# Per-buffer store and load semaphores for the double-buffered attention bias

A Trainium2 kernel in raw Bass, reviewed for correctness before it was run.

## The reference

~~~python
import numpy as np
import jax
import jax.numpy as jnp
def _softmax(x, axis=-1):
    return jax.nn.softmax(x, axis=axis)
def _gelu(x):
    return jax.nn.gelu(x, approximate=True)
def _silu(x):
    return jax.nn.silu(x)
def _sigmoid(x):
    return jax.nn.sigmoid(x)
def _layernorm(x, axis=-1, eps=1e-05):
    m = jnp.mean(x, axis=axis, keepdims=True)
    v = jnp.var(x, axis=axis, keepdims=True)
    return (x - m) / jnp.sqrt(v + eps)
def _scatter_add(tgt, idx, src, axis=0):
    return tgt.at[idx].add(src)
def _segment_sum(src, seg, n):
    return jax.ops.segment_sum(src, seg, n)
kernel_name = 'mk_adj_preln_d1_adj_r2_fc2140'
def setup_inputs(seed: int=0):
    np.random.seed(seed)
    _w = jnp.asarray
    def _rec_inputs():
        import jax
        import jax.numpy as jnp
        _gk = jax.random.key(seed)
        x = -0.000929 + 1 * jax.random.normal(jax.random.fold_in(_gk, 1), (2048, 256), jnp.float32)
        _a = jax.random.bernoulli(jax.random.fold_in(_gk, 2), 0.0078125, (2048, 2048))
        _af = _a.astype(jnp.float32)
        _af = _af * jax.random.uniform(jax.random.fold_in(_gk, 3), (2048, 2048), jnp.float32, 0.05, 5.22011)
        adj = _af
        return (x, adj)
    x, adj = _rec_inputs()
    def _L0_gnn_setup():
        import jax, jax.numpy as jnp
        import numpy as np
        N = 1024
        HID = 256
        H = 8
        key = jax.random.key(seed)
        ks = jax.random.split(key, 8)
        x = jax.random.normal(ks[0], (N, HID), dtype=jnp.float32)
        sp = jax.random.normal(ks[1], (N, N), dtype=jnp.float32)
        zero_mask = jax.random.uniform(ks[2], (N, N)) < 0.2
        spatial_encoding = jnp.where(zero_mask, 0.0, sp)
        edge_encoding = jax.random.normal(ks[3], (N, N), dtype=jnp.float32)
        s = 1.0 / np.sqrt(HID)
        Wq = jax.random.normal(ks[4], (HID, HID * H), dtype=jnp.float32) * s
        Wk = jax.random.normal(ks[5], (HID, HID * H), dtype=jnp.float32) * s
        Wv = jax.random.normal(ks[6], (HID, HID * H), dtype=jnp.float32) * s
        Wout = jax.random.normal(ks[7], (HID * H, HID), dtype=jnp.float32) * (1.0 / np.sqrt(HID * H))
        return {'x': x, 'spatial_encoding': spatial_encoding, 'edge_encoding': edge_encoding, 'Wq': Wq, 'Wk': Wk, 'Wv': Wv, 'Wout': Wout}
    _L0_gnn_all = _L0_gnn_setup()
    _L0_gnn_in = {k: v for k, v in _L0_gnn_all.items() if k in ('Wq', 'Wk', 'Wv', 'Wout')}
    del _L0_gnn_all
    return {'x': x, 'adj': adj, 'L0_gnn_Wq': _L0_gnn_in['Wq'], 'L0_gnn_Wk': _L0_gnn_in['Wk'], 'L0_gnn_Wv': _L0_gnn_in['Wv'], 'L0_gnn_Wout': _L0_gnn_in['Wout']}
def reference(x, adj, L0_gnn_Wq, L0_gnn_Wk, L0_gnn_Wv, L0_gnn_Wout):
    import jax
    import jax.numpy as jnp
    def _L0_gnn_ref(x, spatial_encoding, edge_encoding, Wq, Wk, Wv, Wout):
        import jax, jax.numpy as jnp
        import numpy as np
        N = 1024
        HID = 256
        H = 8
        n, d = x.shape
        h = Wq.shape[1] // d
        scale = d ** (-0.5)
        q = (x @ Wq).reshape(h, n, d)
        k = (x @ Wk).reshape(h, n, d)
        v = (x @ Wv).reshape(h, n, d)
        a = jnp.einsum('hnd,hmd->hnm', q, k) * scale
        a = a + spatial_encoding + edge_encoding
        mask = spatial_encoding == 0.0
        a = jnp.where(mask, -1000000.0, a)
        a = jax.nn.softmax(a, axis=-1)
        a = jnp.where(mask, 0.0, a)
        out = jnp.einsum('hnm,hmd->hnd', a, v)
        out = out.transpose(1, 0, 2).reshape(n, h * d)
        return out @ Wout
    h = jnp.maximum(_layernorm(x, axis=-1), 0.0)
    x = x + _L0_gnn_ref(h, adj, adj, L0_gnn_Wq, L0_gnn_Wk, L0_gnn_Wv, L0_gnn_Wout)
    return x
_drawn_inputs = setup_inputs
def setup_inputs(seed=0):
    import zlib
    import numpy as np
    out = dict(_drawn_inputs(seed))
    spreads = {}
    factors = {}
    for name, (base, spread) in spreads.items():
        noise = np.random.default_rng([zlib.crc32(name.encode()), seed]).standard_normal(out[name].shape)
        drawn = base * np.exp(spread * noise) if base else spread * noise
        out[name] = jnp.asarray(drawn.astype(out[name].dtype))
    for name, factor in factors.items():
        out[name] = (out[name] * factor).astype(out[name].dtype)
    return out
~~~

## The kernel before

This version failed with a semaphore race:

~~~text
SemaphoreRace: Activation (I-2157) waits for semaphore $135 bias_stored >= 16, which can be met by Pool (I-154) (incremented it to 16) and also by Pool (I-162) (incremented it to 32): on hardware the wait may pass after either.
~~~

~~~python
import concourse.bass as bass
from concourse import mybir
from contextlib import ExitStack
def preln_graph_attention(nc, x, adj, wq, wk, wv, wout, out):
    f32, f16, bf16, i32 = mybir.dt.float32, mybir.dt.float16, mybir.dt.bfloat16, mybir.dt.int32
    ALU = mybir.AluOpType
    ACT = mybir.ActivationFunctionType
    AX = mybir.AxisListType
    RED = bass.bass_isa.ReduceOp
    ds = bass.ds
    P = 128
    N, D = x.shape
    H = wq.shape[1] // D
    R = N // H
    KC = D // P
    T = N // P
    CP = H // 2
    BANK = 512
    HALF = N // 2
    XT_GROUPS = KC * N // BANK
    TG = T // 4
    UNITS = 4 * KC * CP
    USES = UNITS + 4 * T
    MASKED = -3.0e38
    REF_MASK = -1.0e6
    P_SCALE = 32768.0
    EPS = 1e-5
    SCALE_INV = float(D) ** 0.5
    adj_t = adj.rearrange("(u r c) m -> c u r m", u=2, c=H)
    x_t = x.rearrange("(u r c) d -> u r c d", u=2, c=H)
    out_t = out.rearrange("(u r c) d -> c u r d", u=2, c=H)
    bias_dram = nc.dram_tensor("bias_dram", [T, P, N], f32, kind="Internal").ap()
    bias_dram_cu = bias_dram.rearrange("(c u) p m -> c u p m", u=2)
    ctx = ExitStack()
    with ctx:
        def sb(name, shape, dt):
            return ctx.enter_context(nc.sbuf_tensor(name, shape, dt))
        def sem(name):
            return ctx.enter_context(nc.semaphore(name))
        w_hi = [sb(f"w{n}_hi", [P, KC, H * D], f16) for n in "qkv"]
        w_lo = [sb(f"w{n}_lo", [P, KC, H * D], f16) for n in "qkv"]
        wo_hi = sb("wo_hi", [P, T, D], f16)
        wo_lo = sb("wo_lo", [P, T, D], f16)
        xT_hi = sb("xT_hi", [P, KC, N], f16)
        xT_lo = sb("xT_lo", [P, KC, N], f16)
        qT = sb("qT", [P, 2, KC, N], f16)
        kT_f = sb("kT", [P, KC * N], f32)
        kT = kT_f.bitcast(f16)[:, :].rearrange("p (s k n) -> p s k n", s=2, k=KC)
        x_nat = kT_f[:, :].rearrange("p (t d) -> p t d", d=D)
        vw_f = sb("vw", [P, T * D], f32)
        vw = vw_f.bitcast(f16)[:, :].rearrange("p (t s d) -> p t s d", s=2, d=D)
        vT = sb("vT", [P, 2, 2, KC, BANK], f16)
        y = sb("y", [P, T, D], f32)
        a = sb("a", [P, 2, N], f32)
        bias = sb("bias", [P, 2, N], f32)
        pt_raw = sb("pt_raw", [P, 2 * N], f32)
        pT = pt_raw.bitcast(f16)[:, 0:2 * N].rearrange("p (s t n) -> p s t n", s=2, n=P)
        raw = pt_raw[:, N:2 * N]
        mask = sb("mask", [P, N], bf16)
        ident = sb("ident", [P, P], f32)
        stats = sb("stats", [P, T, 6], f32)
        mv = sb("mv", [P, T, 2], f32)
        var_e = sb("var_e", [P, T], f32)
        std = sb("std", [P, T], f32)
        rstd = sb("rstd", [P, T], f32)
        newton = sb("newton", [P, T], f32)
        wmax = sb("wmax", [P, 4], f32)
        wall = sb("wall", [P, 4], f32)
        wscale = sb("wscale", [P, 4], f32)
        s_score = sb("s_score", [P, 1], f32)
        s_bias = sb("s_bias", [P, 1], f32)
        kappa = sb("kappa", [P, 1], f32)
        neg_kappa = sb("neg_kappa", [P, 1], f32)
        floor0 = sb("floor0", [P, 1], f32)
        s_out = sb("s_out", [P, 1], f32)
        s_out_inv = sb("s_out_inv", [P, 1], f32)
        ref_mask = sb("ref_mask", [P, 1], f32)
        n_masked = sb("n_masked", [P, T], f32)
        floor_a = sb("floor_a", [P, T], f32)
        floor = sb("floor", [P, T], f32)
        half_max = sb("half_max", [P, 2, 2], f32)
        row_max = sb("row_max", [P, 2], f32)
        shift = sb("shift", [P, 2], f32)
        row_sum = sb("row_sum", [P, 2], f32)
        mask_exp = sb("mask_exp", [P, 2], f32)
        denom = sb("denom", [P, 2], f32)
        rdenom = sb("rdenom", [P, 2], f32)
        stage = [vw_f[:, :], a[:, :, :].rearrange("p u n -> p (u n)"),
                 bias[:, :, :].rearrange("p u n -> p (u n)"), pt_raw[:, :]]
        split_hi = [w[:, :, :].rearrange("p k n -> p (k n)") for w in w_hi] + [wo_hi[:, :, :].rearrange("p t d -> p (t d)")]
        split_lo = [w[:, :, :].rearrange("p k n -> p (k n)") for w in w_lo] + [wo_lo[:, :, :].rearrange("p t d -> p (t d)")]
        work = ctx.enter_context(nc.psum_tensor("work", [P, 4, BANK], f32))
        turn = ctx.enter_context(nc.psum_tensor("turn", [P, 2, BANK], f32))
        yps = ctx.enter_context(nc.psum_tensor("yps", [P, 2, BANK], f32))
        x_loaded = sem("x_loaded")
        w_loaded = [sem(f"w_loaded{n}") for n in "qkvo"]
        xres_loaded = sem("xres_loaded")
        ident_set = sem("ident_set")
        wmax_ready = sem("wmax_ready")
        wall_ready = sem("wall_ready")
        wscale_ready = sem("wscale_ready")
        w_hi_ready = sem("w_hi_ready")
        w_split = sem("w_split")
        small = sem("small")
        var_ready = sem("var_ready")
        std_ready = sem("std_ready")
        x_normed = sem("x_normed")
        bank_filled = sem("bank_filled")
        bank_free = sem("bank_free")
        unit_hi = sem("unit_hi")
        turned = sem("turned")
        turn_hi = sem("turn_hi")
        turn_free = sem("turn_free")
        shift_ready = sem("shift_ready")
        bias_used = sem("bias_used")
        p_ready = sem("p_ready")
        denom_ready = sem("denom_ready")
        y_filled = sem("y_filled")
        y_free = sem("y_free")
        y_chain = sem("y_chain")
        y_final = sem("y_final")
        raw_loaded = sem("raw_loaded")
        mask_made = sem("mask_made")
        adj_scaled = sem("adj_scaled")
        bias_made = sem("bias_made")
        floor_made = sem("floor_made")
        bias_stored = sem("bias_stored")
        bias_loaded = sem("bias_loaded")
        out_stored = sem("out_stored")
        VF = [("V", 0), ("V", 1), ("F", 0), ("V", 2), ("F", 1), ("V", 3), ("F", 2), ("F", 3)]
        QK_UNITS = 2 * KC * CP
        block = ctx.enter_context(nc.Block())
        @block.sync
        def _(sp):
            sp.dma_start(x_nat, x.rearrange("(t p) d -> p t d", p=P)).then_inc(x_loaded, 16)
            for n, w in enumerate((wq, wk, wv)):
                sp.dma_start(stage[n].rearrange("p (k n) -> p k n", k=KC),
                             w.rearrange("(k p) n -> p k n", p=P)).then_inc(w_loaded[n], 16)
            sp.dma_start(stage[3].rearrange("p (t d) -> p t d", d=D),
                         wout.rearrange("(t p) d -> p t d", p=P)).then_inc(w_loaded[3], 16)
            for u in range(2):
                sp.dma_start(y[:, u:T:2, :], x_t[u]).then_inc(xres_loaded, 16)
            sp.wait_ge(w_split, 4)
            sp.dma_start(raw, adj_t[0, 0]).then_inc(raw_loaded, 16)
            sp.wait_ge(mask_made, 1)
            sp.wait_ge(adj_scaled, 1)
            sp.dma_start(raw, adj_t[0, 1]).then_inc(raw_loaded, 16)
            with sp.Fori(1, T // 2) as i:
                for u in range(2):
                    sp.wait_ge(mask_made, 2 * i + u)
                    sp.wait_ge(adj_scaled, 2 * i + u)
                    sp.dma_start(raw, adj_t[ds(i, 1), u].rearrange("o r m -> (o r) m")).then_inc(raw_loaded, 16)
            sp.wait_ge(bias_stored, 16 * T)
            with sp.Fori(1, H) as h:
                with sp.Fori(0, T // 2) as i:
                    for u in range(2):
                        sp.wait_ge(bias_used, T * h + 2 * i + u - 1)
                        sp.dma_start(bias[:, u, :], bias_dram_cu[ds(i, 1), u].rearrange("o p m -> (o p) m")
                                     ).then_inc(bias_loaded, 16)
        @block.gpsimd
        def _(pool):
            pool.memset(ident[:, :], 0.0).then_inc(ident_set, 1)
            pool.memset(ref_mask[:, :], REF_MASK).then_inc(ident_set, 1)
            pool.wait_ge(ident_set, 2)
            pool.affine_select(out=ident[:, :], in_=ident[:, :], compare_op=ALU.not_equal, fill=1.0, base=0,
                               pattern=[[-1, P]], channel_multiplier=1).then_inc(ident_set, 1)
            for n in range(4):
                pool.wait_ge(wmax_ready, n + 1)
                pool.partition_all_reduce(wall[:, n:n + 1], wmax[:, n:n + 1], P, RED.max).then_inc(wall_ready, 1)
            with pool.Fori(0, T // 2) as i:
                for u in range(2):
                    pool.wait_ge(bias_made, 2 * i + u + 1)
                    pool.dma_start(bias_dram_cu[ds(i, 1), u].rearrange("o p m -> (o p) m"),
                                   bias[:, u, :]).then_inc(bias_stored, 16)
            pool.wait_ge(bias_stored, 16 * T)
        @block.tensor
        def _(pe):
            pe.wait_ge(ident_set, 3)
            for q in range(N // BANK):
                for k in range(KC):
                    n = KC * q + k
                    pe.wait_ge(x_normed, 4 * q + 4)
                    pe.wait_ge(turn_free, n + 1)
                    for j in range(4):
                        last = pe.transpose(turn[:, n % 2, P * j:P * j + P], x_nat[:, 4 * q + j, P * k:P * k + P],
                                            ident[:, :])
                    last.then_inc(turned, 1)
            def project(bank, w, d0, x0):
                for cc in range(2):
                    o = work[:, bank, R * cc:R * cc + R]
                    for k in range(KC):
                        hi = w_hi[w][:, k, ds(d0 + D * cc, P)]
                        lo = w_lo[w][:, k, ds(d0 + D * cc, P)]
                        pe.matmul(o, hi, xT_hi[:, k, ds(x0, R)], start=(k == 0), stop=False)
                        pe.matmul(o, hi, xT_lo[:, k, ds(x0, R)], start=False, stop=False)
                        last = pe.matmul(o, lo, xT_hi[:, k, ds(x0, R)], start=False, stop=(k == KC - 1))
                last.then_inc(bank_filled, 1)
            def fold(bank, slot, pair, w0):
                for m in range(2):
                    o = work[:, bank, D * m:D * m + D]
                    c0 = P * (2 * pair + m)
                    for k in range(KC):
                        hi = vT[:, slot, 0, k, c0:c0 + P]
                        lo = vT[:, slot, 1, k, c0:c0 + P]
                        whi = wo_hi[:, ds(w0 + k, 1), :].rearrange("p o d -> p (o d)")
                        wlo = wo_lo[:, ds(w0 + k, 1), :].rearrange("p o d -> p (o d)")
                        pe.matmul(o, hi, whi, start=(k == 0), stop=False)
                        pe.matmul(o, hi, wlo, start=False, stop=False)
                        last = pe.matmul(o, lo, whi, start=False, stop=(k == KC - 1))
                last.then_inc(bank_filled, 1)
            def scores(h, t, half):
                use = USES * h + UNITS + 4 * t + 2 * half
                pe.wait_ge(bank_free, use + 2)
                for b in range(2):
                    o = work[:, 2 * half + b, :]
                    cols = slice(HALF * half + BANK * b, HALF * half + BANK * b + BANK)
                    for k in range(KC):
                        hi, lo = qT[:, 0, k, ds(P * t, P)], qT[:, 1, k, ds(P * t, P)]
                        pe.matmul(o, hi, kT[:, 0, k, cols], start=(k == 0), stop=False)
                        pe.matmul(o, hi, kT[:, 1, k, cols], start=False, stop=False)
                        last = pe.matmul(o, lo, kT[:, 0, k, cols], start=False, stop=(k == KC - 1))
                    last.then_inc(bank_filled, 1)
            def transposes(h, t, u, j0):
                g = T * h + t
                if j0 == 0:
                    pe.wait_ge(p_ready, g + 1)
                for j in range(j0, j0 + 2):
                    pe.wait_ge(turn_free, XT_GROUPS + TG * g + j + 1)
                    for b in range(4):
                        last = pe.transpose(turn[:, j % 2, P * b:P * b + P],
                                            a[:, u, BANK * j + P * b:BANK * j + P * b + P], ident[:, :])
                    last.then_inc(turned, 1)
            def apply(h, t, u):
                g = T * h + t
                pe.wait_ge(y_free, g + 1)
                for j in range(TG):
                    pe.wait_ge(turn_free, XT_GROUPS + TG * g + j + 3)
                    for m in range(4 * j, 4 * j + 4):
                        pe.matmul(yps[:, u, :], pT[:, 0, m, :], vw[:, m, :, :].rearrange("p s d -> p (s d)"),
                                  start=(m == 0), stop=False)
                        last = pe.matmul(yps[:, u, D:2 * D], pT[:, 1, m, :], vw[:, m, 0, :],
                                         start=False, stop=(m == T - 1))
                last.then_inc(y_filled, 1)
            def head(h):
                base = USES * h
                with pe.Fori(0, CP) as cp:
                    for w in range(2):
                        for dc in range(KC):
                            n = KC * w + dc
                            pe.wait_ge(bank_free, base + 4 * cp + n + 1)
                            project(n, w, 2 * D * cp + P * dc, R * h)
                use = base + QK_UNITS
                pos = {}
                for n, (kind, cp) in enumerate(VF):
                    pos[kind, cp] = 2 * n
                    for s in range(2):
                        i = 2 * n + s
                        pe.wait_ge(bank_free, use + i + 1)
                        if kind == "F":
                            pe.wait_ge(bank_free, use + pos["V", cp] + 2 + 4)
                        if kind == "V":
                            project(i % 4, 2, 2 * D * cp + P * s, R * h)
                        else:
                            fold(i % 4, cp % 2, s, KC * h)
                scores(h, 0, 0)
                scores(h, 0, 1)
                with pe.Fori(0, T // 2 - 1) as i:
                    for u in range(2):
                        tile_step(h, 2 * i + u, u)
                tile_step(h, T - 2, 0)
                transposes(h, T - 1, 1, 0)
                transposes(h, T - 1, 1, 2)
                apply(h, T - 1, 1)
            def tile_step(h, t, u):
                scores(h, t + 1, 0)
                transposes(h, t, u, 0)
                scores(h, t + 1, 1)
                transposes(h, t, u, 2)
                apply(h, t, u)
            pe.wait_ge(w_split, 4)
            pe.wait_ge(turn_free, XT_GROUPS + 2)
            head(0)
            with pe.Fori(1, H) as h:
                head(h)
        @block.scalar
        def _(act):
            act.wait_ge(var_ready, 1)
            act.activation(std[:, :], var_e[:, :], ACT.Sqrt).then_inc(std_ready, 1)
            for n in range(4):
                act.wait_ge(wscale_ready, n + 1)
                act.activation(split_hi[n], stage[n], ACT.Copy, scale=wscale[:, n:n + 1]).then_inc(w_hi_ready, 1)
                if n == 0:
                    for g in range(XT_GROUPS):
                        q, k = g // KC, g % KC
                        act.wait_ge(turned, g + 1)
                        act.activation(xT_hi[:, k, BANK * q:BANK * q + BANK], turn[:, g % 2, :], ACT.Relu
                                       ).then_inc(turn_hi, 1)
            def bias_tile(t, u):
                act.wait_ge(raw_loaded, 16 * (t + 1))
                if not isinstance(t, int):
                    act.wait_ge(bias_stored, 16 * (t - 1))
                    act.wait_ge(bias_used, t - 1)
                act.activation(bias[:, u, :].rearrange("p (c r) -> p c r", c=H),
                               raw.rearrange("p (r c) -> p c r", c=H), ACT.Copy,
                               scale=s_bias[:, 0:1]).then_inc(adj_scaled, 1)
            def unit(use, n, dst, bank, scale):
                act.wait_ge(bank_filled, use + 1)
                act.activation(dst, bank, ACT.Copy, scale=scale).then_inc(unit_hi, 1)
            def split_p(h, t, j0):
                g = T * h + t
                for j in range(j0, j0 + 2):
                    act.wait_ge(turned, XT_GROUPS + TG * g + j + 1)
                    act.activation(pT[:, 0, 4 * j:4 * j + 4, :].rearrange("p t n -> p (t n)"), turn[:, j % 2, :],
                                   ACT.Copy, scale=P_SCALE).then_inc(turn_hi, 1)
            def exp(h, t, u):
                g = T * h + t
                act.wait_ge(shift_ready, g + 1)
                act.activation(a[:, u, :], a[:, u, :], ACT.Exp, bias=shift[:, u:u + 1], scale=kappa[:, 0:1],
                               accum_out=row_sum[:, u:u + 1]).then_inc(p_ready, 1)
                act.activation(mask_exp[:, u:u + 1], shift[:, u:u + 1], ACT.Exp, bias=ref_mask[:, 0:1],
                               scale=1.0).then_inc(denom_ready, 1)
            def head(h, first):
                base = USES * h
                with act.Fori(0, CP) as cp:
                    for w, dst in ((0, qT), (1, kT)):
                        for dc in range(KC):
                            n = KC * w + dc
                            unit(base + 4 * cp + n, n, dst[:, 0, dc, ds(BANK * cp, BANK)], work[:, n, :], 1.0)
                if first:
                    bias_tile(0, 0)
                use = base + QK_UNITS
                for n, (kind, cp) in enumerate(VF):
                    for s in range(2):
                        i = 2 * n + s
                        if kind == "V":
                            unit(use + i, i, vT[:, cp % 2, 0, s, :], work[:, i % 4, :], 1.0)
                        else:
                            t0 = 4 * cp + 2 * s
                            unit(use + i, i, vw[:, t0:t0 + 2, 0, :],
                                 work[:, i % 4, :].rearrange("p (t d) -> p t d", d=D), 1.0 / P_SCALE)
                if first:
                    bias_tile(1, 1)
                exp(h, 0, 0)
                with act.Fori(0, T // 2 - 1) as i:
                    for u in range(2):
                        split_p(h, 2 * i + u, 0)
                        split_p(h, 2 * i + u, 2)
                        exp(h, 2 * i + u + 1, 1 - u)
                        if first:
                            bias_tile(2 * i + u + 2, u)
                split_p(h, T - 2, 0)
                split_p(h, T - 2, 2)
                exp(h, T - 1, 1)
                split_p(h, T - 1, 0)
                split_p(h, T - 1, 2)
            act.wait_ge(small, SMALL_SCALES)
            head(0, True)
            with act.Fori(1, H) as h:
                head(h, False)
            with act.Fori(0, T // 2) as i:
                for u in range(2):
                    act.wait_ge(y_final, 2 * i + u + 1)
                    act.dma_start(out_t[ds(i, 1), u].rearrange("o r d -> (o r) d"),
                                  y[:, ds(2 * i + u, 1), :].rearrange("p o d -> p (o d)")).then_inc(out_stored, 16)
            act.wait_ge(out_stored, 16 * T)
        @block.vector
        def _(dve):
            dve.nop().then_inc(bank_free, 4)
            dve.nop().then_inc(turn_free, 2)
            dve.nop().then_inc(y_free, 2)
            chain = [0]
            def link(ins):
                chain[0] += 1
                ins.then_inc(small, 1)
                dve.wait_ge(small, chain[0])
            dve.wait_ge(x_loaded, 16)
            for t in range(T):
                last = dve.bn_stats(stats[:, t, :], x_nat[:, t, :])
            link(last)
            for t in range(T):
                last = dve.bn_aggr(mv[:, t, :], stats[:, t, :])
            link(last)
            dve.tensor_scalar(var_e[:, :], mv[:, :, 1], EPS, None, ALU.add).then_inc(var_ready, 1)
            dve.wait_ge(w_loaded[0], 16)
            dve.tensor_reduce(wmax[:, 0:1], stage[0], AX.X, ALU.max, apply_absolute_value=True).then_inc(wmax_ready, 1)
            dve.wait_ge(std_ready, 1)
            link(dve.reciprocal(rstd[:, :], std[:, :]))
            link(dve.tensor_tensor(newton[:, :], rstd[:, :], rstd[:, :], ALU.mult))
            link(dve.tensor_tensor(newton[:, :], newton[:, :], var_e[:, :], ALU.mult))
            link(dve.tensor_scalar(newton[:, :], newton[:, :], -0.5, 1.5, ALU.mult, ALU.add))
            link(dve.tensor_tensor(rstd[:, :], rstd[:, :], newton[:, :], ALU.mult))
            for t in range(T):
                dve.tensor_scalar(x_nat[:, t, :], x_nat[:, t, :], mv[:, t, 0:1], rstd[:, t:t + 1],
                                  ALU.subtract, ALU.mult).then_inc(x_normed, 1)
            def scale_of(n, least):
                dve.wait_ge(wall_ready, n + 1)
                s = wscale[:, n:n + 1]
                link(dve.tensor_scalar(s, wall[:, n:n + 1], least, None, ALU.max))
                link(dve.tensor_scalar(s.bitcast(i32), s.bitcast(i32), 0x7f800000, None, ALU.bitwise_and))
                link(dve.reciprocal(s, s))
                dve.tensor_scalar(s, s, 64.0, None, ALU.mult).then_inc(wscale_ready, 1)
            def split_w(n):
                dve.wait_ge(w_hi_ready, n + 1)
                dve.wait_ge(wscale_ready, n + 1)
                dve.scalar_tensor_tensor(out=split_lo[n], in0=stage[n], scalar=wscale[:, n:n + 1], in1=split_hi[n],
                                         op0=ALU.mult, op1=ALU.subtract).then_inc(w_split, 1)
            LEAST = [2.0 ** -20, 2.0 ** -20, 2.0 ** -30, 2.0 ** -30]
            scale_of(0, LEAST[0])
            split_w(0)
            for g in range(XT_GROUPS):
                q, k = g // KC, g % KC
                dve.wait_ge(turn_hi, g + 1)
                dve.scalar_tensor_tensor(out=xT_lo[:, k, BANK * q:BANK * q + BANK], in0=turn[:, g % 2, :], scalar=0.0,
                                         in1=xT_hi[:, k, BANK * q:BANK * q + BANK], op0=ALU.max, op1=ALU.subtract
                                         ).then_inc(turn_free, 1)
            for n in range(1, 4):
                dve.wait_ge(w_loaded[n], 16)
                dve.tensor_reduce(wmax[:, n:n + 1], stage[n], AX.X, ALU.max, apply_absolute_value=True
                                  ).then_inc(wmax_ready, 1)
            for n in range(1, 4):
                scale_of(n, LEAST[n])
            dve.wait_ge(wscale_ready, 4)
            link(dve.tensor_tensor(s_score[:, :], wscale[:, 0:1], wscale[:, 1:2], ALU.mult))
            link(dve.tensor_scalar(s_score[:, :], s_score[:, :], SCALE_INV, None, ALU.mult))
            link(dve.tensor_scalar(s_bias[:, :], s_score[:, :], 2.0, None, ALU.mult))
            link(dve.tensor_scalar(floor0[:, :], s_score[:, :], REF_MASK, None, ALU.mult))
            link(dve.reciprocal(kappa[:, :], s_score[:, :]))
            link(dve.tensor_scalar(neg_kappa[:, :], kappa[:, :], -1.0, None, ALU.mult))
            link(dve.tensor_tensor(s_out[:, :], wscale[:, 2:3], wscale[:, 3:4], ALU.mult))
            link(dve.reciprocal(s_out_inv[:, :], s_out[:, :]))
            assert chain[0] == SMALL_SCALES
            for n in range(1, 4):
                split_w(n)
            dve.wait_ge(xres_loaded, 32)
            yf = y[:, :, :].rearrange("p t d -> p (t d)")
            dve.tensor_scalar(yf, yf, s_out[:, 0:1], None, ALU.mult).then_inc(y_chain, 1)
            def bias_tile(t, u):
                dve.wait_ge(raw_loaded, 16 * (t + 1))
                if not (isinstance(t, int) and t == 0):
                    dve.wait_ge(bias_made, t)
                col = ds(t, 1)
                dve.tensor_scalar(mask[:, :], raw, 0.0, 0.0, ALU.is_equal, ALU.add, accum_out=n_masked[:, col]
                                  ).then_inc(mask_made, 1)
                dve.wait_ge(mask_made, t + 1)
                dve.wait_ge(adj_scaled, t + 1)
                dve.scalar_tensor_tensor(out=bias[:, u, :].rearrange("p (c r) -> p c r", c=H),
                                         in0=mask[:, :].rearrange("p (r c) -> p c r", c=H), scalar=MASKED,
                                         in1=bias[:, u, :].rearrange("p (c r) -> p c r", c=H),
                                         op0=ALU.mult, op1=ALU.add).then_inc(bias_made, 1)
                dve.tensor_scalar(floor_a[:, col], n_masked[:, col], 0.0, MASKED, ALU.is_equal, ALU.mult
                                  ).then_inc(floor_made, 1)
                dve.wait_ge(floor_made, 2 * t + 1)
                dve.tensor_scalar(floor[:, col], floor_a[:, col], floor0[:, 0:1], None, ALU.add
                                  ).then_inc(floor_made, 1)
            def unit(use, count, dst, bank, hi, scale):
                dve.wait_ge(unit_hi, count)
                if scale == 1.0:
                    dve.tensor_tensor(dst, bank, hi, ALU.subtract).then_inc(bank_free, 1)
                else:
                    dve.scalar_tensor_tensor(out=dst, in0=bank, scalar=scale, in1=hi, op0=ALU.mult,
                                             op1=ALU.subtract).then_inc(bank_free, 1)
            def add_bias(h, t, u, half, first):
                use = USES * h + UNITS + 4 * t + 2 * half
                dve.wait_ge(bank_filled, use + 2)
                if half == 0:
                    if first:
                        dve.wait_ge(bias_made, t + 1)
                        dve.wait_ge(floor_made, 2 * t + 2)
                    else:
                        dve.wait_ge(bias_loaded, 16 * (T * h + t - T + 1))
                cols = slice(HALF * half, HALF * half + HALF)
                dve.tensor_tensor_reduce(a[:, u, cols], work[:, 2 * half:2 * half + 2, :].rearrange("p b n -> p (b n)"),
                                         bias[:, u, cols], 1.0, MASKED, ALU.add, ALU.max,
                                         half_max[:, u, half:half + 1]).then_inc(bank_free, 2)
            def row_shift(h, t, u):
                g = T * h + t
                dve.wait_ge(bank_free, USES * h + UNITS + 4 * t + 4 + 4)
                dve.tensor_scalar(row_max[:, u:u + 1], half_max[:, u, 0:1], half_max[:, u, 1:2],
                                  floor[:, ds(t, 1)], ALU.max, ALU.max).then_inc(bias_used, 1)
                dve.wait_ge(bias_used, g + 1)
                dve.tensor_scalar(shift[:, u:u + 1], row_max[:, u:u + 1], neg_kappa[:, 0:1], None, ALU.mult
                                  ).then_inc(shift_ready, 1)
            def split_p(h, t, j0):
                g = T * h + t
                for j in range(j0, j0 + 2):
                    dve.wait_ge(turn_hi, XT_GROUPS + TG * g + j + 1)
                    dve.scalar_tensor_tensor(out=pT[:, 1, 4 * j:4 * j + 4, :].rearrange("p t n -> p (t n)"),
                                             in0=turn[:, j % 2, :], scalar=P_SCALE,
                                             in1=pT[:, 0, 4 * j:4 * j + 4, :].rearrange("p t n -> p (t n)"),
                                             op0=ALU.mult, op1=ALU.subtract).then_inc(turn_free, 1)
            def update_y(h, t, u, last):
                g = T * h + t
                dve.wait_ge(denom_ready, g + 1)
                dve.scalar_tensor_tensor(out=denom[:, u:u + 1], in0=mask_exp[:, u:u + 1], scalar=n_masked[:, ds(t, 1)],
                                         in1=row_sum[:, u:u + 1], op0=ALU.mult, op1=ALU.add).then_inc(y_chain, 1)
                dve.wait_ge(y_chain, 3 * g + 2)
                dve.reciprocal(rdenom[:, u:u + 1], denom[:, u:u + 1]).then_inc(y_chain, 1)
                yt = y[:, ds(t, 1), :].rearrange("p o d -> p (o d)")
                dve.wait_ge(y_chain, 3 * g + 3)
                dve.wait_ge(y_filled, g + 1)
                dve.scalar_tensor_tensor(out=yt, in0=yps[:, u, 0:D], scalar=rdenom[:, u:u + 1], in1=yt,
                                         op0=ALU.mult, op1=ALU.add).then_inc(y_chain, 1)
                dve.wait_ge(y_chain, 3 * g + 4)
                dve.scalar_tensor_tensor(out=yt, in0=yps[:, u, D:2 * D], scalar=rdenom[:, u:u + 1], in1=yt,
                                         op0=ALU.mult, op1=ALU.add).then_inc(y_free, 1)
            def head(h, first):
                base = USES * h
                hi0 = UNITS * h
                with dve.Fori(0, CP) as cp:
                    for w, dst in ((0, qT), (1, kT)):
                        for dc in range(KC):
                            n = KC * w + dc
                            cols = ds(BANK * cp, BANK)
                            unit(base + 4 * cp + n, hi0 + 4 * cp + n + 1, dst[:, 1, dc, cols], work[:, n, :],
                                 dst[:, 0, dc, cols], 1.0)
                if first:
                    bias_tile(0, 0)
                use = base + QK_UNITS
                for n, (kind, cp) in enumerate(VF):
                    for s in range(2):
                        i = 2 * n + s
                        count = hi0 + QK_UNITS + i + 1
                        if kind == "V":
                            unit(use + i, count, vT[:, cp % 2, 1, s, :], work[:, i % 4, :], vT[:, cp % 2, 0, s, :], 1.0)
                        else:
                            t0 = 4 * cp + 2 * s
                            unit(use + i, count, vw[:, t0:t0 + 2, 1, :],
                                 work[:, i % 4, :].rearrange("p (t d) -> p t d", d=D), vw[:, t0:t0 + 2, 0, :],
                                 1.0 / P_SCALE)
                if first:
                    bias_tile(1, 1)
                add_bias(h, 0, 0, 0, first)
                add_bias(h, 0, 0, 1, first)
                row_shift(h, 0, 0)
                with dve.Fori(0, T // 2 - 1) as i:
                    for u in range(2):
                        t = 2 * i + u
                        add_bias(h, t + 1, 1 - u, 0, first)
                        split_p(h, t, 0)
                        add_bias(h, t + 1, 1 - u, 1, first)
                        row_shift(h, t + 1, 1 - u)
                        split_p(h, t, 2)
                        update_y(h, t, u, False)
                        if first:
                            bias_tile(t + 2, u)
                add_bias(h, T - 1, 1, 0, first)
                split_p(h, T - 2, 0)
                add_bias(h, T - 1, 1, 1, first)
                row_shift(h, T - 1, 1)
                split_p(h, T - 2, 2)
                update_y(h, T - 2, 0, False)
                split_p(h, T - 1, 0)
                split_p(h, T - 1, 2)
                update_y(h, T - 1, 1, False)
            head(0, True)
            with dve.Fori(1, H) as h:
                head(h, False)
            dve.wait_ge(y_free, H * T + 2)
            for t in range(T):
                dve.tensor_scalar(y[:, t, :], y[:, t, :], s_out_inv[:, 0:1], None, ALU.mult).then_inc(y_final, 1)
SMALL_SCALES = 2 + 5 + 4 * 3 + 8
_INS = ["x", "adj", "L0_gnn_Wq", "L0_gnn_Wk", "L0_gnn_Wv", "L0_gnn_Wout"]
_OUTS = [((2048, 256), "float32")]
def kernel(**inputs):
    import numpy as _np
    import concourse.bacc as _bacc
    from concourse import mybir as _mybir
    from concourse.bass_utils import run_bass_kernel_spmd as _run
    nc = _bacc.Bacc("TRN2", target_bir_lowering=False, num_devices=1)
    arrays, args = {}, []
    for name in _INS:
        arr = _np.ascontiguousarray(inputs[name])
        arrays[f"in_{name}_dram"] = arr
        args.append(nc.dram_tensor(f"in_{name}_dram", arr.shape, _mybir.dt.from_np(arr.dtype), kind="ExternalInput").ap())
    for i, (shape, dtype) in enumerate(_OUTS):
        dt = _mybir.dt.from_np(_np.dtype(dtype))
        args.append(nc.dram_tensor(f"out_{i}_dram", shape, dt, kind="ExternalOutput").ap())
    preln_graph_attention(nc, *args)
    r = _run(nc, [arrays], core_ids=[0])
    return r.results[0]["out_0_dram"]
~~~

## The change

The bias tiles are built once in head 0, stored to `bias_dram` and reloaded for heads 1 to 7 through a two-slot SBUF buffer. The change gives each slot of `bias` its own store semaphore and its own load semaphore, so that two DMAs in flight never count on the same semaphore. The waits in the scalar, vector, sync and gpsimd programs are rewritten as per-slot counts, with the tile-pair index passed to `bias_tile` and `add_bias`.

~~~diff
--- before.py
+++ after.py
@@ -123,10 +123,10 @@
         mask_made = sem("mask_made")
         adj_scaled = sem("adj_scaled")
         bias_made = sem("bias_made")
         floor_made = sem("floor_made")
-        bias_stored = sem("bias_stored")
-        bias_loaded = sem("bias_loaded")
+        bias_stored = [sem(f"bias_stored{u}") for u in range(2)]
+        bias_loaded = [sem(f"bias_loaded{u}") for u in range(2)]
         out_stored = sem("out_stored")
         VF = [("V", 0), ("V", 1), ("F", 0), ("V", 2), ("F", 1), ("V", 3), ("F", 2), ("F", 3)]
         QK_UNITS = 2 * KC * CP
         block = ctx.enter_context(nc.Block())
@@ -149,15 +149,16 @@
                 for u in range(2):
                     sp.wait_ge(mask_made, 2 * i + u)
                     sp.wait_ge(adj_scaled, 2 * i + u)
                     sp.dma_start(raw, adj_t[ds(i, 1), u].rearrange("o r m -> (o r) m")).then_inc(raw_loaded, 16)
-            sp.wait_ge(bias_stored, 16 * T)
+            for u in range(2):
+                sp.wait_ge(bias_stored[u], 16 * (T // 2))
             with sp.Fori(1, H) as h:
                 with sp.Fori(0, T // 2) as i:
                     for u in range(2):
                         sp.wait_ge(bias_used, T * h + 2 * i + u - 1)
                         sp.dma_start(bias[:, u, :], bias_dram_cu[ds(i, 1), u].rearrange("o p m -> (o p) m")
-                                     ).then_inc(bias_loaded, 16)
+                                     ).then_inc(bias_loaded[u], 16)
         @block.gpsimd
         def _(pool):
             pool.memset(ident[:, :], 0.0).then_inc(ident_set, 1)
             pool.memset(ref_mask[:, :], REF_MASK).then_inc(ident_set, 1)
@@ -170,10 +171,11 @@
             with pool.Fori(0, T // 2) as i:
                 for u in range(2):
                     pool.wait_ge(bias_made, 2 * i + u + 1)
                     pool.dma_start(bias_dram_cu[ds(i, 1), u].rearrange("o p m -> (o p) m"),
-                                   bias[:, u, :]).then_inc(bias_stored, 16)
-            pool.wait_ge(bias_stored, 16 * T)
+                                   bias[:, u, :]).then_inc(bias_stored[u], 16)
+            for u in range(2):
+                pool.wait_ge(bias_stored[u], 16 * (T // 2))
         @block.tensor
         def _(pe):
             pe.wait_ge(ident_set, 3)
             for q in range(N // BANK):
@@ -294,12 +296,12 @@
                         q, k = g // KC, g % KC
                         act.wait_ge(turned, g + 1)
                         act.activation(xT_hi[:, k, BANK * q:BANK * q + BANK], turn[:, g % 2, :], ACT.Relu
                                        ).then_inc(turn_hi, 1)
-            def bias_tile(t, u):
+            def bias_tile(t, u, i=None):
                 act.wait_ge(raw_loaded, 16 * (t + 1))
-                if not isinstance(t, int):
-                    act.wait_ge(bias_stored, 16 * (t - 1))
+                if i is not None:
+                    act.wait_ge(bias_stored[u], 16 * i + 16)
                     act.wait_ge(bias_used, t - 1)
                 act.activation(bias[:, u, :].rearrange("p (c r) -> p c r", c=H),
                                raw.rearrange("p (r c) -> p c r", c=H), ACT.Copy,
                                scale=s_bias[:, 0:1]).then_inc(adj_scaled, 1)
@@ -346,9 +348,9 @@
                         split_p(h, 2 * i + u, 0)
                         split_p(h, 2 * i + u, 2)
                         exp(h, 2 * i + u + 1, 1 - u)
                         if first:
-                            bias_tile(2 * i + u + 2, u)
+                            bias_tile(2 * i + u + 2, u, i)
                 split_p(h, T - 2, 0)
                 split_p(h, T - 2, 2)
                 exp(h, T - 1, 1)
                 split_p(h, T - 1, 0)
@@ -458,17 +460,17 @@
                     dve.tensor_tensor(dst, bank, hi, ALU.subtract).then_inc(bank_free, 1)
                 else:
                     dve.scalar_tensor_tensor(out=dst, in0=bank, scalar=scale, in1=hi, op0=ALU.mult,
                                              op1=ALU.subtract).then_inc(bank_free, 1)
-            def add_bias(h, t, u, half, first):
+            def add_bias(h, t, u, half, first, pair):
                 use = USES * h + UNITS + 4 * t + 2 * half
                 dve.wait_ge(bank_filled, use + 2)
                 if half == 0:
                     if first:
                         dve.wait_ge(bias_made, t + 1)
                         dve.wait_ge(floor_made, 2 * t + 2)
                     else:
-                        dve.wait_ge(bias_loaded, 16 * (T * h + t - T + 1))
+                        dve.wait_ge(bias_loaded[u], 16 * (T // 2) * (h - 1) + 16 * pair + 16)
                 cols = slice(HALF * half, HALF * half + HALF)
                 dve.tensor_tensor_reduce(a[:, u, cols], work[:, 2 * half:2 * half + 2, :].rearrange("p b n -> p (b n)"),
                                          bias[:, u, cols], 1.0, MASKED, ALU.add, ALU.max,
                                          half_max[:, u, half:half + 1]).then_inc(bank_free, 2)
@@ -528,25 +530,25 @@
                                  work[:, i % 4, :].rearrange("p (t d) -> p t d", d=D), vw[:, t0:t0 + 2, 0, :],
                                  1.0 / P_SCALE)
                 if first:
                     bias_tile(1, 1)
-                add_bias(h, 0, 0, 0, first)
-                add_bias(h, 0, 0, 1, first)
+                add_bias(h, 0, 0, 0, first, 0)
+                add_bias(h, 0, 0, 1, first, 0)
                 row_shift(h, 0, 0)
                 with dve.Fori(0, T // 2 - 1) as i:
                     for u in range(2):
                         t = 2 * i + u
-                        add_bias(h, t + 1, 1 - u, 0, first)
+                        add_bias(h, t + 1, 1 - u, 0, first, i + u)
                         split_p(h, t, 0)
-                        add_bias(h, t + 1, 1 - u, 1, first)
+                        add_bias(h, t + 1, 1 - u, 1, first, i + u)
                         row_shift(h, t + 1, 1 - u)
                         split_p(h, t, 2)
                         update_y(h, t, u, False)
                         if first:
                             bias_tile(t + 2, u)
-                add_bias(h, T - 1, 1, 0, first)
+                add_bias(h, T - 1, 1, 0, first, T // 2 - 1)
                 split_p(h, T - 2, 0)
-                add_bias(h, T - 1, 1, 1, first)
+                add_bias(h, T - 1, 1, 1, first, T // 2 - 1)
                 row_shift(h, T - 1, 1)
                 split_p(h, T - 2, 2)
                 update_y(h, T - 2, 0, False)
                 split_p(h, T - 1, 0)
~~~

## The check

The check is the build for the chip, then a run in the instruction-level simulator with its race detector on. The run must end, and the outputs must be finite and agree with the reference within bounds. The ways it can end:

A. it passes
B. a data race: two accesses to the same memory (SBUF, PSUM or DRAM) that nothing orders, a PSUM bank conflict among them
C. a semaphore race: a wait that different increments can meet, or an increment or clear that is not ordered with a wait and can change what the wait sees
D. deadlock or hang: instructions wait on each other for ever, whether the build finds the cycle, the simulator stops, or the run times out
E. NaN or inf turns up in an output or on the way
F. wrong values: finite, but they differ from the reference by more than the check allows
G. a read of memory that was never written or still holds another tile's data, or an access out of bounds
H. the build refuses the kernel: no space, an operand or instruction that the hardware rules do not allow, or a check of the builder such as low-precision accumulation
I. the chip stops the program with an error

## The review, before the run

Constants: H=8, T=16, UNITS=32, USES=96, XT_GROUPS=8, TG=4.

**Store semaphores.** The stores of tiles 0 and 1 can be in flight together. The Trainium skill's DMA page says two in-flight DMAs on one semaphore can satisfy each other's wait, so one semaphore per slot is the right remedy.
- ACT `bias_tile(2*i+u+2, u, i)` waits `bias_stored[u], 16 * i + 16`, which is exactly store i of slot u (tile 2i+u).
- Store i+1 of that slot follows this wait: ACT increments `adj_scaled`, DVE waits for it and increments `bias_made`, and Pool waits `2*i+u+1`. One slot therefore never has two stores in flight.
- Each slot gets 8 stores, 128 in all. SP and Pool wait `16 * (T // 2)` = 128.
- Tiles 0 and 1 pass `i=None` and need no wait. `raw_loaded` already follows `w_split` 4, so the weight staged in `bias` has been consumed.

**Load semaphores.** `add_bias` waits `128*(h-1) + 16*pair + 16`.
- In the loop the tile is 2i+u+1. With u=0 it is slot 1, pair i; with u=1 it is slot 0, pair i+1. Both equal `i + u`. The ends use pair 0 and pair 7. The last target is 128·6+128 = 896, and 7·8 loads of 16 give 896.
- SP waits `bias_used >= T*h+2*i+u-1`, which is `row_shift` of global tile g-2. That follows both halves of its `add_bias` and the DVE wait on the previous load of the slot. One load per slot is in flight.
- All DRAM reads follow both 128 waits, so `bias_dram` is fully written first.

**Other DMA semaphores.** A `raw` load follows `mask_made` and `adj_scaled`, hence both readers' waits. `xres_loaded` (32) and `out_stored` (256) are awaited only at their totals.

**PSUM rotation.** `work`, `turn` and `yps` fill all eight banks.
- `scores` waits `use + 2` with four initial credits, so the previous tile's same half has been released.
- `transposes` waits 8+4g+j+1 with two credits, and `apply` waits +3, meaning DVE has split block j.
- `yps[:, u]` waits `y_free >= g+1` with two credits, so tile g-2 is drained.
- ACT and DVE reads of one `turn` or `work` bank are ordered by `turn_hi` or `unit_hi`.

**SBUF reuse.**
- `pT` is rewritten only after `turned` of tile t+1, which PE issues after `apply(t)`. This rests on matmuls completing in order, as the skill's TensorE page states.
- `a[u]` is rewritten after `split_p(t, 2)`, so its transposes are done.
- `shift`, `row_sum` and `mask_exp` are rewritten after `update_y(t)`, which waits `denom_ready`.
- Head h+1 overwrites `qT`, `kT` and `vw` only after PE products issued behind head h's last `apply`.
- `y_chain` is 1+3g at the start of tile g, so waits 3g+2, 3g+3 and 3g+4 match. `y_free` ends at 130 = H*T+2.

**Deadlock.** In trip t, ACT needs `turned` j=2,3. PE needs DVE's `split_p(t,0)`, which precedes `row_shift(t+1)`. ACT `exp(t+1)` then proceeds. `bias_tile(t+2)` needs only trip t-1's raw release, tile t's store and `row_shift(t)`. No cycle was found.

**Layout and numerics.** Tile t=2c+u holds rows u·1024+8r+c, matching the reference reshape. The `(r c)` to `(c r)` bias permutation matches the key order. Scaled q, k and v have std near 180, `vw` is divided by 32768 to about 2, and P·32768 fits fp16. Masked scores stay finite at -3e38 and exponentiate to zero.

**Least trust.** `apply` and `update_y`, which the earlier run may never have reached. `yps[:, u, 0:D]` never receives a `stop=True`. The first matmul spans all 512 columns with `start=(m == 0)`, so written bits are set, and the skill's PSUM page says the last flag has no effect. This looks safe unless a tool check objects.

No call still treats either list as a single semaphore, and the new expressions use the same affine forms that built before.

A 0.77, B 0.06, C 0.06, D 0.03, E 0.01, F 0.03, G 0.01, H 0.02, I 0.01

Forecast: A

## The result

The version passed the check.

## Why

**What the earlier run decides.** The earlier version stored both `bias` slots on one semaphore. ACT waited `act.wait_ge(bias_stored, 16 * (t - 1))`, and the reported target of 16 is reached only at t=2. Pool can have the stores of tiles 0 and 1 in flight together, because it waits only for `bias_made`. The tool therefore found that increments from either store could meet the wait. That report does not reach the loads.

**Stores now.** ACT waits `act.wait_ge(bias_stored[u], 16 * i + 16)` before it overwrites the slot with tile t=2i+u+2. The next store on that semaphore is of tile t itself.
- Pool issues it only at `bias_made` t+1.
- DVE makes that tile only after `dve.wait_ge(adj_scaled, t + 1)`.
- ACT increments `adj_scaled` only after its store wait.

Store i+1 therefore cannot help to meet the wait for store i. With `16 * i` in its place, ACT could overwrite bytes that the DMA is still reading (not run).

**Loads now.** The old single `bias_loaded` had the same weakness. Load g+1 waits for `bias_used` of g, which needs the row shift of tile g-1 but not the arrival of load g. With one semaphore per slot, SP waits for the row shift of tile g-2. That shift follows DVE's wait for the slot's previous load and, through `bank_free`, both halves that read it.

**The pair index.** In the loop, DVE treats tile 2i+u+1. This is slot 1, pair i for u=0, and slot 0, pair i+1 for u=1, so `i + u` is right in both cases. Two slips show how tight it is (neither was run):
- With `i` for both, slot 0 would be read on the count of its previous load, so old bias or a race would follow.
- With `i + 1` for both, consider u=0 at tile 2i+1. In code order DVE's `add_bias` stands before `row_shift` of that tile. DVE would wait for slot 1's load i+1, and SP would hold that load until the same `row_shift`. That is a deadlock.

**Totals.** Each slot gets 8 stores, 8·16=128, which SP and Pool await. It gets 56 loads, 896, and the last target is 128·6+16·7+16=896.

**From store phase to load phase.** SP waits for both store semaphores at 128 before its first reload. This orders the writes of `bias_dram` before its reads. It also keeps the reloads from overwriting `bias` while the last stores, which no ACT wait covers, still read it.

**The rest of the pipeline.** The PSUM credits, the `y_chain` counts and the reuse of `pT` are unchanged lines. The passing run covers them all to the final output.

**Not settled.** No run changes only the stores or only the loads. That the old load counts would have been reported next follows from reading, not from a run.

## On a chip

Nothing shown ran on a chip. DVE also reads `row_sum` after waiting for `denom_ready`, which the following ACT instruction increments, but the code does not need ACT to finish its instructions in order here: DVE's earlier `split_p` waits on `turn_hi` follow PE's wait on `p_ready`, which the `Exp` that writes `row_sum` increments. The second point rests on the code; the pass itself speaks only for the simulator.

## The review in hindsight

The forecast was right. The deciding step was to check that the next DMA on a slot's semaphore could not be issued before the current wait was met: "One slot therefore never has two stores in flight." It gave the chain through `adj_scaled` and `bias_made`, and did the same for the loads through `bias_used`. Matching totals alone would not have shown this, since the earlier version's store total of 16·T also matched.

The check that `i + u` gives the right pair for both values of u was equally necessary, and the review worked it out instead of trusting the argument.

Its place of least trust, `apply` and `update_y` with the missing `stop=True` on `yps[:, u, 0:D]`, proved harmless in this check: the build and the simulator raised no objection. One omission is small: it did not say that the old `bias_loaded` had the same weakness as the reported `bias_stored`, which is why changing both was needed and not merely tidy.

## What to carry to other kernels

When a DMA semaphore is split per buffer slot, check at least two things for each wait: that the target is 16 times the number of that slot's own transfers up to the one awaited, if each adds 16, and that the slot's next transfer cannot help to meet the wait, as here, where it cannot be issued until the wait has been met. Recompute the slot and the trip index for every unrolled position, above all where the loop works one tile ahead. When a tool reports one shared semaphore, look for others of the same shape, because one report may name just one of them.
